# A change to a kernel

A Trainium2 kernel in raw Bass. Each change is traced through the code before it is run; then its result is given, and at the end why.

## The inputs

The reference program's inputs, by name, type and shape:

~~~text
x: float32 [2, 2048, 512]
ctx_1024: float32 [2, 77, 512]
mask_1x1xSxS2_ik0: int32 [1, 1, 2048, 77]
L0_attn_W_in: float32 [512, 2048]
L0_attn_b_in: float32 [2048]
L0_attn_W_xproj: float32 [1024, 32]
L0_attn_b_xproj: float32 [32]
L0_attn_W_dt: float32 [1024, 1024]
L0_attn_b_dt: float32 [1024]
L0_attn_W_out: float32 [1024, 512]
L0_attn_b_out: float32 [512]
L0_attn_A_log: float32 [1024, 16]
L0_attn_D_param: float32 [1024]
L0_xattn_wq_w: float32 [512, 512]
L0_xattn_wq_b: float32 [512]
L0_xattn_wk_w: float32 [512, 512]
L0_xattn_wk_b: float32 [512]
L0_xattn_wv_w: float32 [512, 512]
L0_xattn_wv_b: float32 [512]
L0_xattn_wo_w: float32 [512, 512]
L0_xattn_wo_b: float32 [512]
L0_ffn_W1: float32 [512, 2048]
L0_ffn_b1: float32 [2048]
L0_ffn_quantum_phases: float32 [2048]
L0_ffn_quantum_weights_real: float32 [2048]
L0_ffn_quantum_weights_imag: float32 [2048]
L0_ffn_W2: float32 [2048, 512]
L0_ffn_b2: float32 [512]
~~~

## The kernel

This version passes the check below. Parts that the changes do not touch are left out, as marked.

~~~python
import math
from contextlib import ExitStack
import concourse.bass as bass
from concourse import mybir
FP32 = mybir.dt.float32
FP16 = mybir.dt.float16
INT32 = mybir.dt.int32
ALU = mybir.AluOpType
ACT = mybir.ActivationFunctionType
AXIS_X = mybir.AxisListType.X
P = 128
BATCH, SEQ, D = 2, 2048, 512
TOKENS = BATCH * SEQ
KD = D // P
INNER, NSTATE = 1024, 16
NJ = INNER // P
CTX = 77
HEADS = 16
DK = D // HEADS
FF = 2048
NF = FF // P
TC = 256
CHUNKS = TOKENS // TC
PER_BATCH = CHUNKS // BATCH
EPS = 1e-5
W_SCALE = 64.0
UNSCALE = 1.0 / W_SCALE
def split_product(nc, out, w, x, start, stop):
    nc.tensor.matmul(out, w[0], x[0], start=start, stop=False)
    nc.tensor.matmul(out, w[0], x[1], start=False, stop=False)
    return nc.tensor.matmul(out, w[1], x[0], start=False, stop=stop)
GS = 4
NG = NSTATE // GS
GROUPS = NJ * NG
DT_AT = (14, 16, 18, 20, 22, 24, 26, 27)
RING, H_RING = 4, 8
def selective_scan_phase(nc, a):
    with ExitStack() as ctx:
        def sb(name, shape, dt=FP32):
            return ctx.enter_context(nc.sbuf_tensor(name, shape, dt))
        def sem(name):
            return ctx.enter_context(nc.semaphore(name))
        half = 2 * KD * 2 * INNER
        w_in = a["region"][:, 0:half].rearrange("p (s k n) -> p s k n", s=2, k=KD)
        w_in = [w_in[:, s, :, :] for s in range(2)]
        w_dt = a["region"][:, half:2 * half].rearrange("p (s k n) -> p s k n", s=2, k=NJ)
        w_dt = [w_dt[:, s, :, :] for s in range(2)]
        w_xp = [sb(f"w_xp_{n}", [P, NJ, 2 * NSTATE], FP16) for n in ("high", "low")]
        b_in = sb("b_in", [P, 2 * NJ])
        b_dt = sb("b_dt", [P, NJ])
        b_dt64 = sb("b_dt64", [P, NJ])
        b_xp = sb("b_xp", [2 * NSTATE, 1])
        d_skip = sb("d_skip", [P, NJ])
        decay = sb("decay", [P, NJ, NSTATE])
        x_t = sb("x_t", [P, KD, TC])
        x16 = [sb(f"x_{n}", [P, 2, KD, TC], FP16) for n in ("high", "low")]
        u16 = [sb(f"u_{n}", [P, NJ, TC], FP16) for n in ("high", "low")]
        u = sb("u", [P, 2, NJ, TC])
        z = sb("z", [P, NJ, TC])
        dt = sb("dt", [P, NJ, TC])
        soft = sb("soft", [P, 4, TC])
        dtu = sb("dtu", [P, 2, TC])
        bc = sb("bc", [2 * NSTATE, TC])
        b_rep = sb("b_rep", [P, NSTATE, TC])
        c_rep = sb("c_rep", [P, NSTATE, TC])
        da = sb("da", [P, RING, GS, TC])
        h = sb("h", [P, H_RING, GS, TC])
        h_last = sb("h_last", [P, NJ, NSTATE])
        zeros = sb("zeros", [P, GS])
        y = sb("y", [P, 2, TC])
        proj = ctx.enter_context(nc.psum_tensor("proj", [P, NJ, TC], FP32))
        bc_ps = ctx.enter_context(nc.psum_tensor("bc_ps", [2 * NSTATE, 512], FP32))
        y_ps = ctx.enter_context(nc.psum_tensor("y_ps", [P, 2, 512], FP32))
        s_w = [sem(f"a_weights_{n}_loaded") for n in range(5)]
        s_wh, s_wl = sem("a_weights_high"), sem("a_weights_low")
        s_small = sem("a_small_loaded")
        s_xh, s_xl, s_uh, s_ul = sem("a_x_high"), sem("a_x_low"), sem("a_u_high"), sem("a_u_low")
        s_x = sem("a_x_loaded")
        s_const = sem("a_decay_ready")
        s_up, s_zp, s_bcp, s_dtp = sem("a_u_psum"), sem("a_z_psum"), sem("a_bc_psum"), sem("a_dt_psum")
        s_u, s_z, s_bc = sem("a_u_ready"), sem("a_z_ready"), sem("a_bc_ready")
        s_abs, s_relu = sem("a_abs_done"), sem("a_relu_done")
        s_sexp, s_soft, s_dt = sem("a_soft_exp_done"), sem("a_soft_ready"), sem("a_dt_ready")
        s_bcd = sem("a_bc_in_dram")
        s_b = [sem(f"a_b_rep_{g}") for g in range(NG)]
        s_c = [sem(f"a_c_rep_{g}") for g in range(NG)]
        s_dtu = sem("a_dtu_ready")
        s_dbu = sem("a_dbu_ready")
        s_da = sem("a_da_ready")
        s_scan = sem("a_scanned")
        s_hz, s_hl = sem("a_h_last_cleared"), sem("a_h_last_saved")
        s_hc = sem("a_hc_ready")
        s_sum = sem("a_summed")
        s_gate = sem("a_skip_added")
        s_y = sem("a_y_ready")
        s_yout = [sem("a_y_stored_even"), sem("a_y_stored_odd")]
        s_kvw, s_ones, s_kvp = sem("a_kv_weights_loaded"), sem("a_ones_ready"), sem("a_kv_psum")
        DBU_CREDIT, SCAN_CREDIT, SUM_CREDIT, GATE_CREDIT, Y_CREDIT, STORE_CREDIT = 2 * NG, RING, H_RING, 2, 1, 16
        block = ctx.enter_context(nc.Block())
        w_xp32 = c_rep[:, 0, :].rearrange("p (k n) -> p k n", k=NJ)
        h_stage, da_stage, b_stage = (t.rearrange(pattern) for t, pattern in (
            (h[:, :, :, :], "p r s t -> p (r s t)"), (da[:, :, :, :], "p r s t -> p (r s t)"), (b_rep[:, :, :], "p s t -> p (s t)")))
        stage_of = (h_stage[:, 0:2048], h_stage[:, 2048:4096], da_stage, h_stage[:, 4096:8192], b_stage)
        pieces = []
        for n, cols in enumerate((slice(0, 4 * P), slice(4 * P, INNER), slice(INNER, 2 * INNER))):
            where = (slice(None), slice(None), cols)
            pieces.append((stage_of[n].rearrange("p (k n) -> p k n", k=KD),
                           a["w_in"].rearrange("(k p) n -> p k n", p=P)[where], w_in[0][where], w_in[1][where]))
        for n in range(2):
            where = (slice(None), slice(n * NJ // 2, (n + 1) * NJ // 2), slice(None))
            pieces.append((stage_of[3 + n].rearrange("p (k n) -> p k n", k=NJ // 2),
                           a["w_dt"].rearrange("(k p) n -> p k n", p=P)[where], w_dt[0][where], w_dt[1][where]))
        def all_chunks(e, main, between=None):
            half = PER_BATCH // 2
            for p in range(2):
                main(p, p, False)
            with e.Fori(1, half) as i:
                for p in range(2):
                    main(i * 2 + p, p, False)
            if between:
                between()
            with e.Fori(half, 2 * half - 1) as i:
                for p in range(2):
                    main(i * 2 + p, p, False)
            for p in range(2):
                main(CHUNKS - 2 + p, p, p == 1)
        @block.sync
        def _(sp):
            def load_x(c):
                sp.dma_start(x_t[:, :, :], a["x_t"].rearrange("(k p) t -> p k t", p=P)[:, :, bass.ds(c * TC, TC)])\
                    .then_inc(s_x, 16)
            def load_rep(rep, row, c, g, done):
                sp.dma_start(rep[:, g * GS:(g + 1) * GS, :],
                             a["bc"][bass.ds(c, 1), row + g * GS:row + (g + 1) * GS, :]
                             .broadcast_to([P, GS, TC])).then_inc(done[g], 16)
            def store_bc(c):
                sp.wait_ge(s_bc, c + 1)
                sp.dma_start(a["bc"][bass.ds(c, 1), :, :].rearrange("a s t -> (a s) t"), bc[:, :]).then_inc(s_bcd, 16)
            def load_b_rep(c, g):
                sp.wait_ge(s_dbu, c * GROUPS + 7 * NG + g + 1 + DBU_CREDIT)
                load_rep(b_rep, 0, c + 1, g, s_b)
            def load_c_rep(c, g):
                sp.wait_ge(s_hc, c * GROUPS + 7 * NG + g + 1)
                load_rep(c_rep, NSTATE, c + 1, g, s_c)
            def store_y(c, j):
                n = c * NJ + j
                sp.wait_ge(s_y, n + 1 + Y_CREDIT)
                sp.dma_start(a["y_t"][j * P:(j + 1) * P, bass.ds(c * TC, TC)], y[:, j % 2, :])\
                    .then_inc(s_yout[j % 2], 16)
            for q in range(2):
                sp.sem_inc(s_yout[q], STORE_CREDIT)
            load_x(0)
            for n in range(2):
                sp.dma_start(pieces[n][0], pieces[n][1]).then_inc(s_w[n], 16)
            sp.dma_start(b_in[:, :], a["b_in"]).then_inc(s_small, 16)
            sp.dma_start(w_xp32, a["w_xproj"].rearrange("(k p) n -> p k n", p=P)).then_inc(s_small, 16)
            sp.dma_start(b_xp[:, :], a["b_xproj"]).then_inc(s_small, 16)
            sp.dma_start(decay[:, :, :], a["a_log"].rearrange("(j p) s -> p j s", p=P)).then_inc(s_small, 16)
            sp.dma_start(b_dt[:, :], a["b_dt"]).then_inc(s_small, 16)
            sp.dma_start(d_skip[:, :], a["d_param"]).then_inc(s_small, 16)
            for n in range(2, 5):
                sp.dma_start(pieces[n][0], pieces[n][1]).then_inc(s_w[n], 16)
            sp.wait_ge(s_xl, 1)
            load_x(1)
            store_bc(0)
            sp.wait_ge(s_bcd, 16)
            for g in range(NG):
                load_rep(b_rep, 0, 0, g, s_b)
            for g in range(NG):
                load_rep(c_rep, NSTATE, 0, g, s_c)
            def main(c, p, last):
                for j in range(NJ):
                    if not last:
                        if j == 5:
                            store_bc(c + 1)
                        if j == 1 and not (isinstance(c, int) and c + 2 >= CHUNKS):
                            sp.wait_ge(s_xl, c + 2)
                            load_x(c + 2)
                    elif j == 1:
                        sp.wait_ge(s_zp, CHUNKS * NJ)
                        for dst, src in a["kv_loads"]:
                            sp.dma_start(dst, src).then_inc(s_kvw, 16)
                        for stage, src, _, _ in a["early_pieces"]:
                            sp.dma_start(stage, src).then_inc(a["s_early"], 16)
                    elif j == 6:
                        sp.wait_ge(s_kvp, BATCH)
                        sp.dma_start(a["y_first"], a["y_t"].rearrange("(j p) t -> p j t", p=P)[:, :, 0:TC])\
                            .then_inc(a["s_y_first"], 16)
                    if not last:
                        if j == 7:
                            sp.wait_ge(s_bcd, (c + 2) * 16)
                            load_b_rep(c, 0)
                            for g in range(1, NG):
                                load_b_rep(c, g)
                                load_c_rep(c, g - 1)
                    if j > 0:
                        store_y(c, j - 1)
                    elif not (isinstance(c, int) and c == 0):
                        store_y(c - 1, NJ - 1)
                if not last:
                    load_c_rep(c, NG - 1)
                else:
                    store_y(c, NJ - 1)
            all_chunks(sp, main)
            for q in range(2):
                sp.wait_ge(s_yout[q], 16 * CHUNKS * NJ // 2 + STORE_CREDIT)
        @block.tensor
        def _(pe):
            def project(w, col, rhs, kn, dst, done, width=P):
                for k in range(kn):
                    last = split_product(nc, dst, [part[:, k, col:col + width] for part in w],
                                         [part[:, k, :] for part in rhs], k == 0, k == kn - 1)
                last.then_inc(done, 1)
            def side(c, p, j, g):
                first = isinstance(c, int) and c == 0
                x = [part[:, p, :, :] for part in x16]
                if j == 0:
                    if g == 0:
                        pe.wait_ge(s_xl, c + 1)
                        if not first:
                            pe.wait_ge(s_abs, c * NJ)
                            pe.wait_ge(s_relu, c * NJ)
                    project(w_in, g * P, x, KD, proj[:, g, :], s_up)
                if j == 1:
                    if g == 0 and not first:
                        pe.wait_ge(s_z, c * NJ)
                    project(w_in, (4 + g) * P, x, KD, proj[:, 4 + g, :], s_up)
                if j == 2:
                    if g == 0:
                        pe.wait_ge(s_u, c * NJ + 4)
                    project(w_in, INNER + g * P, x, KD, proj[:, g, :], s_zp)
                if (j, g) == (3, 1):
                    pe.wait_ge(s_ul, c * 2 + 2)
                    if not first:
                        pe.wait_ge(s_bc, c)
                    project(w_xp, 0, u16, NJ, bc_ps[:, 0:TC], s_bcp, 2 * NSTATE)
                if j * NG + g in DT_AT:
                    t = DT_AT.index(j * NG + g)
                    if t == 4:
                        pe.wait_ge(s_z, c * NJ + 4)
                    project(w_dt, t * P, u16, NJ, proj[:, (t + 4) % NJ, :], s_dtp)
                if j == 7:
                    if g == 0:
                        pe.wait_ge(s_abs, c * NJ + 4)
                        pe.wait_ge(s_relu, c * NJ + 4)
                    project(w_in, INNER + (4 + g) * P, x, KD, proj[:, 4 + g, :], s_zp)
            def sums(c, j, g):
                n = c * NJ + j
                if g == 0:
                    pe.wait_ge(s_gate, n + 1)
                pe.wait_ge(s_hc, n * NG + g + 1)
                for s in range(GS):
                    last = nc.tensor.matmul(y_ps[:, j % 2, 0:TC], a["ident"][:, :], h[:, (j * NG + g) % H_RING, s, :],
                                            start=(g == 0 and s == 0), stop=(g == NG - 1 and s == GS - 1))
                last.then_inc(s_sum, 1)
            pe.sem_inc(s_sum, SUM_CREDIT)
            for j in range(NJ):
                pe.wait_ge(s_wl, (1, 2, 4, 6, 6, 6, 6, 6)[j])
                for g in range(NG):
                    side(0, 0, j, g)
            pe.wait_ge(a["s_ident"], 2)
            def keys_values(j):
                ctx_t, wk, wv, b_v, ones = a["kv_inputs"]
                banks = proj[:, :, :].rearrange("p (b i) t -> p b (i t)", i=2)
                if j == 3:
                    pe.wait_ge(s_kvw, 16 * len(a["kv_loads"]))
                    pe.wait_ge(s_z, CHUNKS * NJ)
                    pe.wait_ge(s_abs, CHUNKS * NJ)
                    pe.wait_ge(s_relu, CHUNKS * NJ)
                    pe.wait_ge(s_ones, 1)
                    for b in range(BATCH):
                        for t in range(KD):
                            for k in range(KD):
                                last = nc.tensor.matmul(banks[:, b, t * CTX:(t + 1) * CTX], wk[:, k, t * P:(t + 1) * P],
                                                        ctx_t[:, k, b, :], start=(k == 0), stop=(k == KD - 1))
                        last.then_inc(s_kvp, 1)
                if j in (4, 5):
                    b = j - 4
                    for k in range(KD):
                        nc.tensor.matmul(banks[0:CTX, BATCH + b, :], ctx_t[:, k, b, :], wv[:, k, :], start=(k == 0), stop=False)
                    nc.tensor.matmul(banks[0:CTX, BATCH + b, :], ones, b_v, start=False, stop=True).then_inc(s_kvp, 1)
            def main(c, p, last):
                for j in range(NJ):
                    for g in range(NG):
                        if not last:
                            side(c + 1, 1 - p, j, g)
                        elif g == 0:
                            keys_values(j)
                        sums(c, j, g)
            all_chunks(pe, main)
        @block.scalar
        def _(act):
            def silu(c, t, dst, col, psum_sem, done):
                act.wait_ge(psum_sem, c * NJ + t // 2 * 2 + 2)
                nc.scalar.activation(dst, proj[:, t, :], ACT.Silu, bias=b_in[:, col:col + 1], scale=UNSCALE)\
                    .then_inc(done, 1)
            def silu_u(c, p, t):
                silu(c, t, u[:, p, t, :], t, s_up, s_u)
            def u_high(c, p, half):
                tiles = slice(4 * half, 4 * half + 4)
                act.wait_ge(s_u, c * NJ + 4 * half + 4)
                nc.scalar.activation(u16[0][:, tiles, :], u[:, p, tiles, :], ACT.Copy).then_inc(s_uh, 1)
            def x_high(c, p):
                act.wait_ge(s_x, (c + 1) * 16)
                nc.scalar.activation(x16[0][:, p, :, :], x_t[:, :, :], ACT.Copy).then_inc(s_xh, 1)
            def silu_z(c, t):
                silu(c, t, z[:, t, :], NJ + t, s_zp, s_z)
            def evacuate_bc(c):
                act.wait_ge(s_bcp, c + 1)
                if not (isinstance(c, int) and c == 0):
                    act.wait_ge(s_bcd, c * 16)
                nc.scalar.activation(bc[:, :], bc_ps[:, 0:TC], ACT.Identity, bias=b_xp[:, 0:1], scale=UNSCALE)\
                    .then_inc(s_bc, 1)
            def soft_exp(c, t0):
                s0 = t0 % 4
                for t in range(t0, t0 + 2):
                    slot = t + 4 if t < 4 else t - 4
                    act.wait_ge(s_dtp, c * NJ + t // 2 * 2 + 2)
                    nc.scalar.activation(soft[:, t % 4, :], proj[:, slot, :], ACT.Abs, bias=b_dt[:, t:t + 1],
                                         scale=UNSCALE).then_inc(s_abs, 1)
                act.wait_ge(s_abs, c * NJ + t0 + 2)
                nc.scalar.activation(soft[:, s0:s0 + 2, :], soft[:, s0:s0 + 2, :], ACT.Exp, scale=-1.0).then_inc(s_sexp, 1)
            def soft_ln(c, half):
                act.wait_ge(s_sexp, c * 4 + 2 * half + 2)
                nc.scalar.activation(soft[:, :, :], soft[:, :, :], ACT.Ln, bias=1.0).then_inc(s_soft, 1)
            def weights_high(n):
                act.wait_ge(s_w[n], 16)
                nc.scalar.activation(pieces[n][2], pieces[n][0], ACT.Copy, scale=W_SCALE).then_inc(s_wh, 1)
            x_high(0, 0)
            weights_high(0)
            weights_high(1)
            act.wait_ge(s_small, 96)
            nc.scalar.activation(w_xp[0][:, :, :], w_xp32, ACT.Copy, scale=W_SCALE).then_inc(s_wh, 1)
            nc.scalar.activation(decay[:, :, :], decay[:, :, :], ACT.Exp).then_inc(s_const, 1)
            weights_high(2)
            for half in range(2):
                for t in range(4 * half, 4 * half + 4):
                    silu_u(0, 0, t)
                u_high(0, 0, half)
                weights_high(3 + half)
            for t in range(4):
                silu_z(0, t)
            evacuate_bc(0)
            soft_exp(0, 0)
            soft_exp(0, 2)
            soft_ln(0, 0)
            act.wait_ge(s_dt, 1)
            soft_exp(0, 4)
            act.wait_ge(s_const, 2)
            x_high(1, 1)
            def side(c, p, g, last):
                if g == 0:
                    soft_exp(c, 6)
                    soft_ln(c, 1)
                if g == 7:
                    act.wait_ge(s_y, c * NJ + Y_CREDIT)
                    for t in range(4, 8):
                        silu_z(c, t)
                if last:
                    banks = proj[:, :, :].rearrange("p (b i) t -> p b (i t)", i=2)
                    if g in (18, 19):
                        b = g - 18
                        act.wait_ge(s_kvp, b + 1)
                        for t in range(KD):
                            nc.scalar.activation(a["k_t"][:, b, t, :], banks[:, b, t * CTX:(t + 1) * CTX], ACT.Identity,
                                                 bias=a["b_k"][:, t:t + 1])
                    if g in (26, 30):
                        b = (g - 26) // 4
                        act.wait_ge(s_kvp, BATCH + b + 1)
                        nc.scalar.activation(a["v"][:, b, :], banks[0:CTX, BATCH + b, :], ACT.Copy)
                    return
                if g == 9:
                    act.wait_ge(s_gate, c * NJ + GATE_CREDIT)
                    for t in range(4):
                        silu_u(c + 1, 1 - p, t)
                    u_high(c + 1, 1 - p, 0)
                if g == 13:
                    for t in range(4, 8):
                        silu_u(c + 1, 1 - p, t)
                    u_high(c + 1, 1 - p, 1)
                if g == 16 and not (isinstance(c, int) and c + 2 >= CHUNKS):
                    act.wait_ge(s_zp, (c + 1) * NJ)
                    x_high(c + 2, p)
                if g == 18:
                    evacuate_bc(c + 1)
                if g == 21:
                    act.wait_ge(s_dt, c * 2 + 2)
                    soft_exp(c + 1, 0)
                if g == 23:
                    act.wait_ge(s_y, c * NJ + 4 + Y_CREDIT)
                    for t in range(4):
                        silu_z(c + 1, t)
                if g == 25:
                    soft_exp(c + 1, 2)
                    soft_ln(c + 1, 0)
                if g == 29:
                    act.wait_ge(s_dt, (c + 1) * 2 + 1)
                    soft_exp(c + 1, 4)
            def main(c, p, last):
                for g in range(GROUPS):
                    j = g // NG
                    if g in (0, GROUPS // 2):
                        act.wait_ge(s_dt, c * 2 + 1 + 2 * g // GROUPS)
                    act.wait_ge(s_scan, c * GROUPS + g + 1)
                    for s in range(GS):
                        st = g % NG * GS + s
                        last_exp = nc.scalar.activation(da[:, g % RING, s, :], dt[:, j, :], ACT.Exp,
                                                        scale=decay[:, j, st:st + 1])
                    last_exp.then_inc(s_da, 1)
                    side(c, p, g, last)
            all_chunks(act, main)
        @block.vector
        def _(dve):
            def relu(c, t0, t1, after_scan):
                for t in range(t0, t1):
                    slot = t + 4 if t < 4 else t - 4
                    dve.wait_ge(s_abs, c * NJ + t // 2 * 2 + 2)
                    if after_scan:
                        dve.wait_ge(s_da, (c - 1) * GROUPS + (t + 1) * NG)
                        dve.wait_ge(s_dtu, (c - 1) * NJ + t + 1)
                    nc.vector.tensor_scalar(dt[:, t, :], proj[:, slot, :], b_dt64[:, t:t + 1], 0.0, ALU.add, ALU.max)\
                        .then_inc(s_relu, 1)
            def add_soft(c, half):
                tiles = slice(4 * half, 4 * half + 4)
                dve.wait_ge(s_soft, c * 2 + half + 1)
                dve.wait_ge(s_relu, c * NJ + 4 * half + 4)
                nc.vector.scalar_tensor_tensor(dt[:, tiles, :], dt[:, tiles, :], UNSCALE, soft[:, :, :],
                                               ALU.mult, ALU.add).then_inc(s_dt, 1)
            def weights_low(high, stage, low, n):
                dve.wait_ge(s_wh, n + 1)
                nc.vector.scalar_tensor_tensor(low, stage, W_SCALE, high, ALU.mult, ALU.subtract).then_inc(s_wl, 1)
            def dbu(c, p, j, g):
                m = c * GROUPS + j * NG + g
                if g == 0:
                    dve.wait_ge(s_dtu, c * NJ + j + 1)
                if j == 0:
                    dve.wait_ge(s_b[g], (c + 1) * 16)
                dve.wait_ge(s_sum, m + 1)
                nc.vector.tensor_tensor(h[:, (j * NG + g) % H_RING, :, :],
                                        dtu[:, j % 2:j % 2 + 1, :].broadcast_to([P, GS, TC]),
                                        b_rep[:, g * GS:(g + 1) * GS, :], ALU.mult).then_inc(s_dbu, 1)
            def scans(c, j, g):
                m = c * GROUPS + j * NG + g
                r, r_h = (j * NG + g) % RING, (j * NG + g) % H_RING
                dve.wait_ge(s_da, m + 1)
                dve.wait_ge(s_dbu, m + 1 + DBU_CREDIT)
                dve.wait_ge(s_hl, m + 1)
                for s in range(GS):
                    st = g * GS + s
                    last = nc.vector.tensor_tensor_scan(h[:, r_h, s, :], da[:, r, s, :], h[:, r_h, s, :],
                                                        h_last[:, j, st:st + 1], ALU.mult, ALU.add)
                last.then_inc(s_scan, 1)
            def gate(c, p, j):
                n = c * NJ + j
                dve.wait_ge(s_sum, (n + 1) * NG + SUM_CREDIT)
                dve.wait_ge(s_yout[j % 2], (c * (NJ // 2) + j // 2) * 16 + STORE_CREDIT)
                nc.vector.scalar_tensor_tensor(y[:, j % 2, :], u[:, p, j, :], d_skip[:, j:j + 1], y_ps[:, j % 2, 0:TC],
                                               ALU.mult, ALU.add).then_inc(s_gate, 1)
# ... lines 459 to 461 left out
            for n in range(2):
                weights_low(pieces[n][2], pieces[n][0], pieces[n][3], n)
            weights_low(w_xp[0][:, :, :], w_xp32, w_xp[1][:, :, :], 2)
            dve.wait_ge(s_const, 1)
            nc.vector.tensor_scalar(decay[:, :, :], decay[:, :, :], -1.0, None, ALU.mult).then_inc(s_const, 1)
            nc.vector.tensor_scalar(b_dt64[:, :], b_dt[:, :], W_SCALE, None, ALU.mult).then_inc(s_const, 1)
            for n in range(2, 5):
                weights_low(pieces[n][2], pieces[n][0], pieces[n][3], n + 1)
            dve.wait_ge(s_const, 3)
            relu(0, 0, 4, False)
# ... lines 472 to 503 left out
        def _(pool):
            def dt_times_u(c, p, j):
                n = c * NJ + j
                if j in (0, 4):
                    pool.wait_ge(s_dt, c * 2 + 1 + j // 4)
                pool.wait_ge(s_u, n + 1)
                pool.wait_ge(s_dbu, n * NG + NG)
                nc.gpsimd.tensor_tensor(dtu[:, j % 2, :], dt[:, j, :], u[:, p, j, :], ALU.mult).then_inc(s_dtu, 1)
            def finish_y(c, p, j):
                n = c * NJ + j
                pool.wait_ge(s_gate, n + 1 + GATE_CREDIT)
                pool.wait_ge(s_z, n + 1)
                nc.gpsimd.tensor_tensor(y[:, j % 2, :], y[:, j % 2, :], z[:, j, :], ALU.mult).then_inc(s_y, 1)
            def x_low(c, p):
                pool.wait_ge(s_xh, c + 1)
                nc.gpsimd.tensor_tensor(x16[1][:, p, :, :], x_t[:, :, :], x16[0][:, p, :, :], ALU.subtract).then_inc(s_xl, 1)
            def u_low(c, p, half):
                tiles = slice(4 * half, 4 * half + 4)
                pool.wait_ge(s_uh, c * 2 + half + 1)
                nc.gpsimd.tensor_tensor(u16[1][:, tiles, :], u[:, p, tiles, :], u16[0][:, tiles, :], ALU.subtract)\
                    .then_inc(s_ul, 1)
            def clear_h_last():
                nc.gpsimd.memset(h_last[:, :, :], 0.0).then_inc(s_hz, 1)
# ... lines 527 to 572 left out
            def between():
                pool.wait_ge(s_hl, (PER_BATCH + 1) * GROUPS)
                clear_h_last()
            all_chunks(pool, main, between)
LANES = P // DK
HU = HEADS // LANES
NT = TC // P
NU = NF // 2
TWO_PI = 2.0 * math.pi
ROUND = 1.5 * 2.0 ** 23
MASKED = 1.0e9
def attention_ffn_phase(nc, a):
    with ExitStack() as ctx:
        def sb(name, shape, dt=FP32):
            return ctx.enter_context(nc.sbuf_tensor(name, shape, dt))
        def ps(name, shape):
            return ctx.enter_context(nc.psum_tensor(name, shape, FP32))
        def sem(name):
            return ctx.enter_context(nc.semaphore(name))
# ... lines 592 to 640 left out
        stages = act_parts + unit_parts
        pieces = [(stage, src, split_of[:, 0, k:k + 4, :], split_of[:, 1, k:k + 4, :]) for (stage, src, _, _), (split_of, k)
                  in zip(a["early_pieces"], ((w_out, 0), (w_out, 4), (w_q, 0), (w_o, 0)))]
        for name, w, k_step in (("w_1", w_1, 1), ("w_2", w_2, 4)):
            for k in range(0, w.shape[2], k_step):
                stage = stages[len(pieces) % 4].rearrange("p (k n) -> p k n", k=k_step)
                pieces.append((stage, a[name].rearrange("(k p) n -> p k n", p=P)[:, k:k + k_step, :],
                               w[:, 0, k:k + k_step, :], w[:, 1, k:k + k_step, :]))
        OUT_SPLIT, Q_O_SPLIT, W1_SPLIT, W2_SPLIT = 2, 4, 8, 12
# ... lines 650 to 675 left out
        def all_chunks(e, front_back):
            front_back(0, 0, True, False)
            front_back(1, 0, True, True)
            with e.Fori(2, PER_BATCH) as c:
                front_back(c, 0, True, True)
            with e.Fori(PER_BATCH, CHUNKS - 1) as c:
                front_back(c, 1, True, True)
            front_back(CHUNKS - 1, 1, True, True)
            front_back(CHUNKS, 1, False, True)
        @block.sync
        def _(sp):
            def load(dst, src, s):
                sp.dma_start(dst, src).then_inc(s, 16)
            def load_mask(c, batch):
                load(mask_i[:, :, :], a["mask"].rearrange("(t p) s -> p t s", p=P)
                     [:, bass.ds((c - batch * PER_BATCH) * NT, NT), :], s_mask)
            def load_y(c):
                if not (isinstance(c, int) and c == 1):
                    sp.wait_ge(s_yl, c)
                load(y_t[:, :, :], a["y_t"].rearrange("(j p) t -> p j t", p=P)[:, :, bass.ds(c * TC, TC)], s_yt)
# ... lines 696 to 701 left out
            for n in range(4, 8):
                load(pieces[n][0], pieces[n][1], s_stage[n % 4])
            load_y(1)
            for n in range(8, len(pieces)):
                sp.wait_ge(s_wlo, n - 3)
                load(pieces[n][0], pieces[n][1], s_stage[n % 4])
            def front_back(c, batch, front, back):
                if front and back:
                    sp.wait_ge(s_keep, c * 2)
                    load_mask(c, batch)
                if front and not (isinstance(c, int) and c == CHUNKS - 1):
                    if back:
                        load_y(c + 1)
                    sp.wait_ge(s_r["outproj"], (c + 1) * NT)
                    load(x_in[:, :, :], a["x"].rearrange("(t p) d -> p t d", p=P)[:, bass.ds((c + 1) * NT, NT), :], s_xin)
                if back:
                    sp.wait_ge(s_x["w2"], c * NT)
                    load(a["out"].rearrange("(t p) d -> p t d", p=P)[:, bass.ds((c - 1) * NT, NT), :], x3[:, :, :], s_out)
# ... lines 720 to 722 left out
        def _(pe):
            mm = nc.tensor.matmul
            def transposes(src, dst, done):
                for t in range(NT):
                    for k in range(KD):
                        last = nc.tensor.transpose(dst[:, k, t * P:(t + 1) * P], src[:, t, k * P:(k + 1) * P], ident[:, :])
                last.then_inc(done, 1)
            def natural(lhs, w, kn, t, k0, k1, done):
                for k in range(k0, k1):
                    last = split_product(nc, nat[:, t, :], [lhs[:, s, k, t * P:(t + 1) * P] for s in range(2)],
                                         [w[:, s, k, :] for s in range(2)], k == 0, k == kn - 1)
                if k1 == kn:
                    last.then_inc(done, 1)
            def hidden(b, n):
                if n == 0:
                    pe.wait_ge(s_x2l, b + 1)
                pe.wait_ge(s_h, b * NU + max(n - 1, 0))
                for i in range(2):
                    f = 2 * n + i
                    for k in range(KD):
                        last = split_product(nc, fps[:, n % 2, i, :], [w_1[:, s, k, f * P:(f + 1) * P] for s in range(2)],
                                             [x2_16[:, s, k, :] for s in range(2)], k == 0, k == KD - 1)
                    last.then_inc(s_hp, 1)
            def scores(c, t, batch, lanes):
                for lane in lanes:
# ... lines 748 to 750 left out
                    else:
                        pe.wait_ge(s_sc, c * 8 + unit - 1)
                    rows_of = slice(lane * DK, (lane + 1) * DK)
                    for i in range(HU):
                        last = mm(sps[:, unit % 2, i * CTX:(i + 1) * CTX],
# ... lines 756 to 758 left out
            def probs_t(c, t, quarters):
                pe.wait_ge(s_pn, c * NT + t + 1)
                for n in quarters:
                    unit = t * 4 + n
                    if unit < 2:
                        pe.wait_ge(s_sc, c * 8 + 8)
                    else:
                        pe.wait_ge(s_pt, c * 8 + unit - 1)
                    for i in range(4):
                        last = nc.tensor.transpose(sps[0:CTX, unit % 2, i * P:(i + 1) * P], pr[:, t, 4 * n + i, :], ident[:, :])
                    last.then_inc(s_ptp, 1)
            def second(b, t, n0, n1):
                for n in range(n0, n1):
                    pe.wait_ge(s_actl, b * NU + n + 1)
                    natural(act16, w_2, NF, t, 2 * n, 2 * n + 2, s_nat["w2"])
            def attend(c, t, batch):
                pe.wait_ge(s_pt, c * 8 + 4 * t + 4)
                for hh in range(HEADS):
                    r = DK * (hh % LANES)
                    last = mm(tr[r:r + DK, hh // LANES, t * P:(t + 1) * P], v[:, batch, hh * DK:(hh + 1) * DK],
                              p_t[0:CTX, HU * (hh % LANES) + hh // LANES, :], start=True, stop=True)
                last.then_inc(s_avp, 1)
# ... lines 781 to 861 left out
        def _(act):
            def weights_high(n):
                if n < 4:
                    act.wait_ge(a["s_early"], 4 * 16)
                else:
                    act.wait_ge(s_stage[n % 4], 16 * (n // 4))
                nc.scalar.activation(pieces[n][2], pieces[n][0], ACT.Copy, scale=W_SCALE).then_inc(s_whi, 1)
            def y_high(c):
                act.wait_ge(s_yt, c * 16)
                nc.scalar.activation(y16[:, 0, :, :], y_t[:, :, :], ACT.Copy).then_inc(s_yh, 1)
# ... lines 872 to 883 left out
            def deviation(n, i, c):
                act.wait_ge(s_mv[n], c + 1)
                nc.scalar.activation(std[:, i, :], mv[:, i, :, 1], ACT.Sqrt, bias=eps[:, 0:1]).then_inc(s_sd[n], 1)
            def hid_out(b, n):
                act.wait_ge(s_actl, b * NU + max(n - 2, 0))
                act.wait_ge(s_hp, b * NF + 2 * n + 2)
                for i in range(2):
                    f = 2 * n + i
                    nc.scalar.activation(arg[:, n % 3, i, :], fps[:, n % 2, i, :], ACT.Identity,
                                         bias=turns[:, f:f + 1], scale=UNSCALE * 0.1 / TWO_PI)
                for i in range(2):
                    f = 2 * n + i
                    last = nc.scalar.activation(hid[:, n % 3, i, :], fps[:, n % 2, i, :], ACT.Identity,
                                                bias=b_1[:, f:f + 1], scale=UNSCALE)
                last.then_inc(s_h, 1)
            def sine(b, n):
                act.wait_ge(s_fr, b * NU + n + 1)
                nc.scalar.activation(arg[:, n % 3, :, :], arg[:, n % 3, :, :], ACT.Sin, scale=6.283185).then_inc(s_sin, 1)
            def relu(b, n):
                act.wait_ge(s_mix, b * NF + 2 * n + 2)
                if n == 0:
                    act.wait_ge(s_nat["w2"], b * NT)
                nc.scalar.activation(act16[:, 0, 2 * n:2 * n + 2, :], hid[:, n % 3, :, :], ACT.Relu).then_inc(s_act, 1)
            def exps(c, t):
                act.wait_ge(s_sma, (c * NT + t) * 3 + 3)
                nc.scalar.activation(pr[:, t, :, :], pr[:, t, :, :], ACT.Exp).then_inc(s_pexp, 1)
            def probs_out(c, t):
                for n in range(4):
                    act.wait_ge(s_ptp, c * 8 + t * 4 + n + 1)
                    if n == 0:
                        act.wait_ge(s_avp, c * NT + t)
                    nc.scalar.activation(p_t[0:CTX, 4 * n:4 * n + 4, :],
                                         sps[0:CTX, n % 2, :].rearrange("p (h t) -> p h t", h=4), ACT.Copy).then_inc(s_pt, 1)
# ... lines 917 to 987 left out
        def _(dve):
            chain = {"n": 0}
            def link(ins):
                chain["n"] += 1
                ins.then_inc(s_chain, 1)
                dve.wait_ge(s_chain, chain["n"])
            def weights_low(n):
                dve.wait_ge(s_whi, n + 1)
                nc.vector.scalar_tensor_tensor(pieces[n][3], pieces[n][0], W_SCALE, pieces[n][2], ALU.mult, ALU.subtract)\
                    .then_inc(s_wlo, 1)
            def low_of_tr(dst, high_done, count, done):
                dve.wait_ge(high_done, count)
                nc.vector.tensor_tensor(dst[:, 1, :, :], tr[:, :, :], dst[:, 0, :, :], ALU.subtract).then_inc(done, 1)
# ... lines 1001 to 1006 left out
            link(nc.vector.tensor_scalar(tmp[:, 2, :], theta[:, :], 1.0 / TWO_PI, ROUND, ALU.mult, ALU.add))
            link(nc.vector.tensor_scalar(tmp[:, 2, :], tmp[:, 2, :], ROUND, None, ALU.subtract))
            link(nc.vector.scalar_tensor_tensor(theta[:, :], tmp[:, 2, :], -6.28125, theta[:, :], ALU.mult, ALU.add))
            link(nc.vector.scalar_tensor_tensor(theta[:, :], tmp[:, 2, :], -(TWO_PI - 6.28125), theta[:, :], ALU.mult, ALU.add))
            link(nc.vector.tensor_scalar(turns[:, :], theta[:, :], 1.0 / TWO_PI, None, ALU.mult))
            link(nc.vector.tensor_scalar(tmp[:, 0, :], turns[:, :], 0.25, None, ALU.add))
            link(nc.vector.tensor_copy(tmp[:, 1, :], turns[:, :]))
            for i in range(2):
# ... lines 1015 to 1018 left out
            last.then_inc(s_parv, 1)
            link(nc.vector.tensor_scalar(b_q[:, :], b_q[:, :], DK ** -0.5, None, ALU.mult))
            link(nc.vector.scalar_tensor_tensor(turns[:, :], b_1[:, :], 0.1 / TWO_PI, turns[:, :], ALU.mult, ALU.add))
            dve.wait_ge(s_par, 1)
            link(nc.vector.tensor_tensor(tmp[:, 0, :], tmp[:, 0, :], w_re[:, :], ALU.mult))
            link(nc.vector.tensor_tensor(tmp[:, 1, :], tmp[:, 1, :], w_im[:, :], ALU.mult))
            link(nc.vector.tensor_tensor(tmp[:, 0, :], tmp[:, 0, :], tmp[:, 1, :], ALU.add))
            link(nc.vector.tensor_scalar(tmp[:, 0, :], tmp[:, 0, :], 0.1, None, ALU.mult))
            nc.vector.tensor_tensor(gain[:, :], tmp[:, 0, :], w_im[:, :], ALU.mult).then_inc(s_parv, 1)
            dve.wait_ge(s_parv, 2)
            weights_low(2)
            weights_low(3)
            def residual(n, c, x, xb_sem, into, tiles=range(NT)):
                for t in tiles:
                    dve.wait_ge(s_nat[n], c * NT + t + 1)
                    if t == 0:
                        dve.wait_ge(xb_sem, c + 1)
                    nc.vector.scalar_tensor_tensor(into[:, t, :], nat[:, t, :], UNSCALE, x[:, t, :], ALU.mult, ALU.add)\
                        .then_inc(s_r[n], 1)
            def statistics(n, i, c, x):
                for t in range(NT):
                    dve.wait_ge(s_r[n], c * NT + t + 1)
                    nc.vector.bn_stats(stats[:, i, t, :], x[:, t, :]).then_inc(s_st[n], 1)
                dve.wait_ge(s_st[n], (c + 1) * NT)
                dve.sem_inc(s_tick, 1)
                for t in range(NT):
                    last = nc.vector.bn_aggr(mv[:, i, t, :], stats[:, i, t, :])
                last.then_inc(s_mv[n], 1)
            def normalize(n, i, c, x):
                dve.wait_ge(s_sd[n], c + 1)
                nc.vector.reciprocal(rstd[:, i, :], std[:, i, :]).then_inc(s_rs[n], 1)
                dve.wait_ge(s_rs[n], c + 1)
                for t in range(NT):
                    nc.vector.tensor_scalar(x[:, t, :], x[:, t, :], mv[:, i, t, 0:1], rstd[:, i, t:t + 1],
                                            ALU.subtract, ALU.mult).then_inc(s_x[n], 1)
            def whole_turns(b, n):
                dve.wait_ge(s_h, b * NU + n + 1)
                nc.vector.tensor_scalar(whole[:, n % 2, :, :], arg[:, n % 3, :, :], ROUND, ROUND, ALU.add, ALU.subtract)\
                    .then_inc(s_wh, 1)
            def mix(b, n):
                dve.wait_ge(s_sin, b * NU + n + 1)
                for i in range(2):
                    f = 2 * n + i
                    nc.vector.scalar_tensor_tensor(hid[:, n % 3, i, :], arg[:, n % 3, i, :], gain[:, f:f + 1],
                                                   hid[:, n % 3, i, :], ALU.mult, ALU.add).then_inc(s_mix, 1)
            def act_low(b, n):
                dve.wait_ge(s_act, b * NU + n + 1)
                nc.vector.scalar_tensor_tensor(act16[:, 1, 2 * n:2 * n + 2, :], hid[:, n % 3, :, :], 0.0,
                                               act16[:, 0, 2 * n:2 * n + 2, :], ALU.max, ALU.subtract).then_inc(s_actl, 1)
            def unit(b, n):
                if n < NU:
                    whole_turns(b, n)
                if 0 < n <= NU:
                    mix(b, n - 1)
                if n > 1:
                    act_low(b, n - 2)
            def mask(c):
                dve.wait_ge(s_mask, (c + 1) * 16)
                nc.vector.tensor_scalar(keep[:, :, :], mask_i[:, :, :], 0.0, None, ALU.not_equal).then_inc(s_keep, 1)
                dve.wait_ge(s_keep, c * 2 + 1)
                nc.vector.tensor_scalar(fill[:, :, :], keep[:, :, :], 1.0, MASKED, ALU.subtract, ALU.mult).then_inc(s_keep, 1)
            def masked(c, t, lanes):
                for lane in lanes:
                    unit = t * LANES + lane
                    dve.wait_ge(s_scp, c * 8 + unit + 1)
                    if lane == 0:
                        dve.wait_ge(s_keep, c * 2 + 2)
                    nc.vector.tensor_tensor(pr[:, t, HU * lane:HU * (lane + 1), :],
                                            sps[:, unit % 2, 0:HU * CTX].rearrange("p (h k) -> p h k", k=CTX),
                                            keep[:, t:t + 1, :].broadcast_to([P, HU, CTX]), ALU.mult).then_inc(s_sc, 1)
            def softmax_a(c, t):
                base = (c * NT + t) * 3
                dve.wait_ge(s_sc, c * 8 + (t + 1) * LANES)
                nc.vector.tensor_tensor(pr[:, t, :, :], pr[:, t, :, :], fill[:, t:t + 1, :].broadcast_to([P, HEADS, CTX]),
                                        ALU.add).then_inc(s_sma, 1)
                dve.wait_ge(s_sma, base + 1)
                nc.vector.tensor_reduce(smax[:, t, :], pr[:, t, :, :], AXIS_X, ALU.max).then_inc(s_sma, 1)
                dve.wait_ge(s_sma, base + 2)
                nc.vector.tensor_tensor(pr[:, t, :, :], pr[:, t, :, :],
                                        smax[:, t, :].unsqueeze(2).broadcast_to([P, HEADS, CTX]), ALU.subtract)\
                    .then_inc(s_sma, 1)
            def softmax_b(c, t):
                dve.wait_ge(s_pexp, c * NT + t + 1)
                nc.vector.tensor_reduce(ssum[:, t, :], pr[:, t, :, :], AXIS_X, ALU.add).then_inc(s_ss, 1)
                dve.wait_ge(s_ss, c * NT + t + 1)
                nc.vector.reciprocal(sinv[:, t, :], ssum[:, t, :]).then_inc(s_smb, 1)
# ... lines 1105 to 1172 left out
            def add_bias(x, row, done):
                nc.gpsimd.tensor_tensor(x[:, :, :], x[:, :, :], rows[:, row:row + 1, :].broadcast_to([P, NT, D]), ALU.add)\
                    .then_inc(done, 1)
            def bias_x_in(c):
                pool.wait_ge(s_xin, (c + 1) * 16)
                add_bias(x_in, 0, s_xb["xin"])
            def fraction(b, n):
                pool.wait_ge(s_wh, b * NU + n + 1)
                nc.gpsimd.tensor_tensor(arg[:, n % 3, :, :], arg[:, n % 3, :, :], whole[:, n % 2, :, :], ALU.subtract)\
                    .then_inc(s_fr, 1)
            def probs(c, t):
                pool.wait_ge(s_smb, c * NT + t + 1)
                nc.gpsimd.tensor_tensor(pr[:, t, :, :], pr[:, t, :, :],
                                        sinv[:, t, :].unsqueeze(2).broadcast_to([P, HEADS, CTX]), ALU.mult).then_inc(s_pn, 1)
            def y_low(c):
                pool.wait_ge(s_yh, c + 1)
                nc.gpsimd.tensor_tensor(y16[:, 1, :, :], y_t[:, :, :], y16[:, 0, :, :], ALU.subtract).then_inc(s_yl, 1)
# ... lines 1190 to 1213 left out
def program(nc, a):
    with ExitStack() as ctx:
        def sb(name, shape, dt=FP32):
            return ctx.enter_context(nc.sbuf_tensor(name, shape, dt))
# ... lines 1218 to 1224 left out
        def rows_of(name, k0=0):
            return a[name].rearrange("(k p) n -> p k n", p=P)[:, k0:k0 + 4, :]
        a = dict(
# ... lines 1228 to 1230 left out
            s_y_first=ctx.enter_context(nc.semaphore("y_first_loaded")),
            s_ident=ctx.enter_context(nc.semaphore("identity_ready")),
            s_early=ctx.enter_context(nc.semaphore("early_weights_loaded")),
            kv_inputs=(ctx_t, wk, wv, b_v, ones),
            kv_loads=((ctx_t, a["ctx_t"].rearrange("(k p) b t -> p k b t", p=P)), (wk, rows_of("wk_t")),
                      (wv, rows_of("wv_t")), (b_v, a["b_v"]), (b_k, a["b_k"])),
            early_pieces=[(parts[2 + n].rearrange("p (k n) -> p k n", k=4), src, None, None) for n, src in enumerate(
                (rows_of("w_out"), rows_of("w_out", 4), rows_of("wq_t"), rows_of("wo_t")))],
            w_1_split=region[:, 0:4 * 4096].rearrange("p (s k n) -> p s k n", s=2, k=KD),
# ... lines 1240 to 1243 left out
def kernel(**inputs):
# ... lines 1245 to 1247 left out
    def arr(name):
        return np.asarray(inputs[name])
    def columns(v):
        return np.ascontiguousarray(v.reshape(-1, P).T)
# ... lines 1252 to 1273 left out
    for name, value in arrays.items():
        sent[f"dram_{name}"] = np.ascontiguousarray(value)
        aps[name] = nc.dram_tensor(f"dram_{name}", value.shape, mybir.dt.from_np(value.dtype), kind="ExternalInput").ap()
    aps["bc"] = nc.dram_tensor("bc_dram", (CHUNKS, 2 * NSTATE, TC), FP32, kind="Internal").ap()
    aps["y_t"] = nc.dram_tensor("y_t_dram", (INNER, TOKENS), FP32, kind="Internal").ap()
    aps["out"] = nc.dram_tensor("result", (TOKENS, D), FP32, kind="ExternalOutput").ap()
# ... lines 1280 to 1283 left out
~~~

## The check

Each version is built for the chip and then run in the instruction-level simulator with its race detector on. The run must end, and the outputs must be finite and agree with the reference within bounds. A version can fail by a data race, a semaphore race, a deadlock, NaN or inf, wrong values, a read of memory that it has not written, or a refusal by the build. The simulator fills memory that was never written with NaN and refuses most reads of bytes that still belong to an earlier tile.

## Change 1, to the kernel above

~~~diff
--- before.py
+++ after.py
@@ -107,8 +107,8 @@
             pieces.append((stage_of[n].rearrange("p (k n) -> p k n", k=KD),
                            a["w_in"].rearrange("(k p) n -> p k n", p=P)[where], w_in[0][where], w_in[1][where]))
         for n in range(2):
-            where = (slice(None), slice(n * NJ // 2, (n + 1) * NJ // 2), slice(None))
-            pieces.append((stage_of[3 + n].rearrange("p (k n) -> p k n", k=NJ // 2),
+            where = (slice(None), slice(None), slice(n * INNER // 2, (n + 1) * INNER // 2))
+            pieces.append((stage_of[3 + n].rearrange("p (k n) -> p k n", k=NJ),
                            a["w_dt"].rearrange("(k p) n -> p k n", p=P)[where], w_dt[0][where], w_dt[1][where]))
         def all_chunks(e, main, between=None):
             half = PER_BATCH // 2
@@ -164,6 +164,7 @@
             load_x(1)
             store_bc(0)
             sp.wait_ge(s_bcd, 16)
+            sp.wait_ge(s_wl, 6)
             for g in range(NG):
                 load_rep(b_rep, 0, 0, g, s_b)
             for g in range(NG):
@@ -255,7 +256,7 @@
                 last.then_inc(s_sum, 1)
             pe.sem_inc(s_sum, SUM_CREDIT)
             for j in range(NJ):
-                pe.wait_ge(s_wl, (1, 2, 4, 6, 6, 6, 6, 6)[j])
+                pe.wait_ge(s_wl, (1, 2, 4, 5, 5, 6, 6, 6)[j])
                 for g in range(NG):
                     side(0, 0, j, g)
             pe.wait_ge(a["s_ident"], 2)
~~~

### Trace

1. The diff, hunk by hunk.
 - Hunk 1: the two `w_dt` pieces (indices 3 and 4) become column halves over all 8 k, instead of k halves over all columns. It touches `h_stage[:, 4096:8192]`, `b_stage` and both parts of `w_dt`.
 - Hunk 2: SP gains `sp.wait_ge(s_wl, 6)` before the first `b_rep` and `c_rep` loads.
 - Hunk 3: in the first chunk PE's `s_wl` thresholds at j = 3 and j = 4 fall from 6 to 5.

2. Shapes in hunk 1. `n * INNER // 2` gives 0, 512, 1024, so the columns are 0:512 and 512:1024. Each stage holds 4096 fp32 per partition: `h_stage[:, 4096:8192]` is 4096, and `b_stage` is 16·256 = 4096. With k = 8, n is 512. The source view `(k p) n -> p k n` cut by columns is [128, 8, 512], and so are `w_dt[0][where]` and `w_dt[1][where]`. The fp16 targets have a row step of 1024 and inner step 1. Copy on ACT and `scalar_tensor_tensor` on DVE take SBUF operands with partitions in dim 0 and two free dims, the form of the `w_in` pieces. The two pieces cover columns 0 to 1023 once.

3. What does `s_wl` count? The DVE order is piece 0 → 1, piece 1 → 2, `w_xp` → 3, piece 2 → 4, piece 3 → 5, piece 4 → 6. `weights_low` with n = 4 waits `s_wh` 5, which ACT reaches by `weights_high(3)`: pieces 0, 1, `w_xp`, 2, 3. Thus `s_wl` 5 means that high and low of columns 0:512 are written. All increments come from DVE's strict FIFO, so a threshold of 5 names one instruction.

4. Which columns does PE read under threshold 5? `DT_AT` = 14, 16, 18, 20, 22, 24, 26, 27.
 - j = 3 covers 12 to 15: t = 0, columns 0:128.
 - j = 4 covers 16 to 19: t = 1 and 2, columns 128:384.
 - j = 5 covers 20 to 23: t = 3 (384:512) and t = 4 (512:640), after the wait for 6.
 - The last, 27, is t = 7 in j = 6, columns 896:1024, also after 6.
 Each product runs k = 0 to 7, and piece 3 now holds every k. While PE reads columns below 384, ACT and DVE may write columns from 512 up: disjoint bytes in each k row.

5. Did the old 6 at j = 3 protect anything else on PE? The product at (3,1) reads `w_xp`, complete at 3, and `u16`. The product t = 0 overwrites `proj[:, 4, :]`, which `silu_u(0, 0, 4)` reads. Could PE now arrive early? At (3,1) it executes `pe.wait_ge(s_ul, c * 2 + 2)`, that is 2. The second `u_low` needs `s_uh` 2, and `u_high` half 1 first waits `s_u` 8. All eight `silu_u` reads are finished by then. Slots 0 to 3 at t = 4 still have `s_z` 4.

6. Does the `b_rep` load still follow the reads of `b_stage`? Formerly `s_bcd` 16 came after `s_bc`, `s_bcp` and PE's 6; now `s_bcp` needs only 5. So `b_stage` could still be in use when `store_bc(0)` lands. The new wait covers that: `s_wl` 6 fires on completion of the DVE read of piece 4, which followed `s_wh` 6, the ACT read, which followed `s_w[4]` 16, the stage DMA. `c_rep`, whose first slot held `w_xp32`, is loaded after it too.

7. The other staged memory. `h` is first written by `dbu` at m = 0, which waits `s_b[0]` 16; that load follows `s_wl` 6, so all ACT and DVE reads of `h_stage` are complete. Slots 4 to 7 come later on the same engine. `da` held piece 2. ACT writes it after `s_dt` 1, which follows `s_soft`, `s_abs`, `s_dtp` and PE's wait for 5; piece 2 is done at 4.

8. Can the SP wait stall the chain? `weights_high(4)` sits after `silu_u` 4 to 7 and `u_high` half 1. Those need `s_up` 8 from PE j = 1, where PE waits only for 2. Piece 4's DMA is issued before `store_bc(0)`. DVE's low of piece 4 precedes `relu(0, 0, 4, False)` and needs only `s_wh` 6. Nothing leading to `s_wl` 6 depends on a `b_rep` load. PE's 6 at j = 5 is met the same way.

9. Lines 459 to 461, 472 to 503 and 527 to 572, in DVE and Pool, are left out. The riskiest new access is the `b_rep` load over `b_stage`, closed by `sp.wait_ge(s_wl, 6)`; next is the early read of `w_dt`, closed by the column split at 512 against a last early column of 383. The forecast is a pass.

Verdict before the run: it passes the check (chance of passing: 94 in 100).

### Result

The version passed the check.

## Why change 1 passed

A near version failed with a data race:

~~~text
RaceCondition: Single-core race (core 0)
WRITE(b_rep) without proper synchronization with prior op READ(b_rep) which is DVE instruction #8, but this WRITE is only synchronized with DVE instructions through #7. The current op is SDMA packets on HWDGE queue of SP (qSPDynamicHW) engines 0,1,2,3,4,5,6,7,8,9,10,11,12,13,14,15 (#14 on engine 0).
[cut]
~~~

From that version to this one:

~~~diff
--- before.py
+++ after.py
@@ -165,4 +165,5 @@
             store_bc(0)
             sp.wait_ge(s_bcd, 16)
+            sp.wait_ge(s_wl, 6)
             for g in range(NG):
                 load_rep(b_rep, 0, 0, g, s_b)
~~~

The riskiest place is the first `load_rep(b_rep, 0, 0, g, s_b)`: `b_rep` is also `b_stage`, the fp32 stage of the last `w_dt` piece. In the kernel before the change, PE waited for `s_wl` 6 at j = 3, so `s_bcp`, `s_bc` and `s_bcd` 16 all came after DVE's last read of that stage. With the threshold at 5, `sp.wait_ge(s_bcd, 16)` no longer implies it.

The near version lacks only `sp.wait_ge(s_wl, 6)`. The message names an SP DMA writing `b_rep` against DVE read #8, ordered only through #7. Counting the printed DVE instructions, piece 3's low half is #7 and piece 4's is #8, if the left-out DVE lines issue none; the pair is therefore likely `load_rep` on `b_rep` against `weights_low` of piece 4. Its sixth increment of `s_wl` is what the added wait requires.

The lowered threshold is sound for PE too. The pieces are now column halves, so `s_wl` 5 completes columns 0:512 for all k, and t = 0 to 2 read only columns 0:384 before PE waits for 6. The deciding rule comes from the code's semaphore chain, and the message confirms it.

On a chip. No chip run of this version is shown, and a pass in the simulator leaves that open.

The trace in hindsight. The forecast was right. Step 6 decided it: `s_bcp` now needs only 5, so `s_bcd` stopped covering `b_stage`, and `s_wl` 6 restores the order. Step 4 closed the other real risk with columns 0:384 against a split at 512. Step 9 states that left-out lines in DVE and Pool were not seen; the pass settles that doubt for the simulator only.

To carry over. When a wait threshold is lowered on one engine, trace every later semaphore chain that ran through the old value, and check whether a reload of a shared staging buffer relied on it; if so, that reload must be ordered after the last reader again, as here by a wait of its own.
